# Two-layer transformer with multi-head attention and routed mixture-of-experts blocks

A Trainium2 kernel in raw Bass, and a series of changes to it. Each change is traced through the code, then its result is given.

The kernel keeps 2048 tokens of width 128 in `x_sb` and updates them through phases, each a block with one instruction stream per engine and its own semaphores. Attention splits queries and keys into three bf16 parts, takes row maxima, and then streams score chunks through three banks of `ps_s`, exponentials on the scalar engine into eight `probs` slots, and products with V into `ps_o`. An MoE layer normalizes, routes tokens to rows in DRAM, runs GELU experts tile by tile or SwiGLU experts in groups of four tiles, with two alternating buffers, and gathers the results back. Counting semaphores order the engines inside a phase, with starting credits such as `pe.sem_inc(h1_done, 2 * F1)` standing for buffers that are free at first. `clear_semaphores` frees the semaphores used so far at the start of each `attention` and `moe_layer`.

## The inputs

The reference program's inputs, by name, type and shape:

~~~text
L0_attn_x: float32 [1, 2048, 128]
L0_attn_Wq: float32 [256, 128]
L0_attn_Wkv_down: float32 [64, 128]
L0_attn_Wk_up: float32 [256, 64]
L0_attn_Wv_up: float32 [256, 64]
L0_attn_Wo: float32 [128, 256]
L0_ffn_Wr: float32 [128, 8]
L0_ffn_br: float32 [8]
L0_ffn_W1: float32 [8, 128, 512]
L0_ffn_b1: float32 [8, 512]
L0_ffn_W2: float32 [8, 512, 256]
L0_ffn_b2: float32 [8, 256]
L0_ffn_W3: float32 [8, 256, 128]
L0_ffn_b3: float32 [8, 128]
L1_attn_Wqkv: float32 [128, 384]
L1_attn_Wo: float32 [128, 128]
L1_ffn_router_w: float32 [32, 128]
L1_ffn_router_bias: float32 [32]
L1_ffn_gate_w: float32 [32, 128, 128]
L1_ffn_up_w: float32 [32, 128, 128]
L1_ffn_down_w: float32 [32, 128, 128]
L1_ffn_sgate_w: float32 [512, 128]
L1_ffn_sup_w: float32 [512, 128]
L1_ffn_sdown_w: float32 [128, 512]
~~~

## The kernel

This version passes the check below. Parts that the changes do not touch are left out, as marked.

~~~python
import numpy as np
import concourse.bass as bass
from concourse import mybir
from contextlib import ExitStack
F32 = mybir.dt.float32
BF16 = mybir.dt.bfloat16
I32 = mybir.dt.int32
U32 = mybir.dt.uint32
ALU = mybir.AluOpType
ACT = mybir.ActivationFunctionType
AX = mybir.AxisListType
P = 128
N = 2048
D = 128
NT = N // P
BANK = 512
NC4 = N // BANK
EPS = 1e-5
class Scope:
    used = []
    def __init__(self, nc, ctx, prefix):
        self.nc, self.ctx, self.prefix = nc, ctx, prefix
    def sb(self, name, shape, dt=F32):
        return self.ctx.enter_context(self.nc.sbuf_tensor(f"{self.prefix}_{name}", shape, dt))
    def ps(self, name, shape, dt=F32):
        return self.ctx.enter_context(self.nc.psum_tensor(f"{self.prefix}_{name}", shape, dt))
    def sem(self, name):
        s = self.nc.alloc_semaphore(f"{self.prefix}_{name}")
        Scope.used.append(s)
        return s
def clear_semaphores(nc):
    nc.clear_and_free_semaphores(Scope.used)
    nc.all_engine_barrier()
    Scope.used = []
def layernorm_phase(nc, prefix, x_sb, xn, xnT, ident):
    with ExitStack() as ctx:
        sc = Scope(nc, ctx, prefix)
        stats = sc.sb("stats", [P, NT, 6])
        meanvar = sc.sb("meanvar", [P, NT, 2])
        std = sc.sb("std", [P, NT])
        rstd = sc.sb("rstd", [P, NT])
        eps = sc.sb("eps", [P, 1])
        tp = sc.ps("tp", [P, NC4, BANK])
        stats_done = sc.sem("stats_done")
        var_done = sc.sem("var_done")
        std_done = sc.sem("std_done")
        rstd_done = sc.sem("rstd_done")
        xn_done = sc.sem("xn_done")
        tp_done = sc.sem("tp_done")
        eps_set = sc.sem("eps_set")
        copied = sc.sem("copied")
        block = ctx.enter_context(nc.Block())
        @block.vector
        def _(dve):
            dve.memset(eps[:, :], EPS).then_inc(eps_set, 1)
            for t in range(NT):
                dve.bn_stats(stats[:, t, :], x_sb[:, t, :]).then_inc(stats_done, 1)
            for t in range(NT):
                dve.wait_ge(stats_done, t + 1)
                dve.bn_aggr(meanvar[:, t, :], stats[:, t, :]).then_inc(var_done, 1)
            dve.wait_ge(std_done, 1)
            dve.reciprocal(rstd[:, :], std[:, :]).then_inc(rstd_done, 1)
            dve.wait_ge(rstd_done, 1)
            for t in range(NT):
                dve.tensor_scalar(xn[:, t, :], x_sb[:, t, :], meanvar[:, t, 0:1], rstd[:, t:t + 1],
                                  ALU.subtract, ALU.mult).then_inc(xn_done, 1)
        @block.scalar
        def _(act):
            act.wait_ge(eps_set, 1)
            act.wait_ge(var_done, NT)
            act.activation(std[:, :], meanvar[:, :, 1], ACT.Sqrt, bias=eps[:, 0:1]).then_inc(std_done, 1)
            for c in range(NC4):
                act.wait_ge(tp_done, 4 * (c + 1))
                act.copy(xnT[:, c * BANK:(c + 1) * BANK], tp[:, c, :]).then_inc(copied, 1)
            act.wait_ge(copied, NC4)
        @block.tensor
        def _(pe):
            for t in range(NT):
                pe.wait_ge(xn_done, t + 1)
                pe.transpose(tp[:, t // 4, (t % 4) * P:(t % 4 + 1) * P], xn[:, t, :], ident[:, :]).then_inc(tp_done, 1)
class AttnShape:
    def __init__(self, heads, hd, units):
# ... lines 83 to 87 left out
        self.W = P // self.G
        self.STEPS = units * NT
        self.CH = self.STEPS * self.G
        self.MPS = 32 // self.STEPS
        self.terms = [(0, 0), (0, 1), (1, 0), (1, 1), (0, 2), (2, 0)]
        self.per = min(P // hd, 6)
        self.stacks = 2 if hd * 6 > 96 else 1
        self.K_MAX = max(96, self.per * hd)
        self.ROW_MAX = 96
def scores_phase(nc, prefix, sh, parts_q, parts_k, max_dram, v_all, attn_tok, ident, ident_bf, scale):
    H, HD, G, W, U, STEPS, CH = sh.H, sh.HD, sh.G, sh.W, sh.U, sh.STEPS, sh.CH
    MCH, SLOTS, SBANKS, SHIFT = 32, 8, 3, 3
    TURNS = MCH + 1 + U
    AHEAD = 12
    LEAD = MCH + AHEAD + 1
    with ExitStack() as ctx:
        sc = Scope(nc, ctx, prefix)
        mq = [sc.sb(f"mq{i}", [P, N], BF16) for i in range(2)]
        mk = [sc.sb(f"mk{i}", [P, N], BF16) for i in range(2)]
        sq = [[sc.sb(f"sq{i}_{j}", [P, N], BF16) for j in range(sh.stacks)] for i in range(2)]
        sk = [[sc.sb(f"sk{i}_{j}", [P, N], BF16) for j in range(sh.stacks)] for i in range(2)]
        vh = [sc.sb(f"vh{i}", [P, NT, W]) for i in range(2)]
        probs = sc.sb("probs", [P, SLOTS, BANK])
        half_max = sc.sb("half_max", [P, 2, NT, 2])
        row_max = sc.sb("row_max", [P, NT])
# ... lines 113 to 136 left out
        FREE_STEPS = SLOTS // G
# ... lines 138 to 178 left out
        def _(sp):
# ... lines 180 to 199 left out
            load_max_rows(0, 0)
            def one(h, par, kind, loads):
                if kind != "last":
                    sp.wait_ge(s_done, h * CH + 1)
                    load_score_stacks(h + 1, 1 - par)
                if kind == "loop":
# ... lines 206 to 211 left out
        def _(pool):
            for i in range(2):
                pool.memset(vh[i][:, :, :], 0.0)
                for t in [mq[i], mk[i]] + sq[i] + sk[i]:
                    pool.memset(t[:, :].bitcast(U32), 0)
            pool.memset(o_sb[0][:, 0:1], 0.0).then_inc(zeroed, 1)
            pool.wait_ge(zeroed, 1)
            for i in range(2):
# ... lines 220 to 227 left out
            copy_v(1, 1)
            def one(h, par, kind, loads):
                if kind == "loop":
                    pool.wait_ge(pv_done, FREE_STEPS + (h + 1) * STEPS)
                    copy_v(h + 2, par)
            run_rounds(pool, one)
        @block.tensor
        def _(pe):
            def turn(number, slot, kind, what, h, par, loads):
                pe.wait_ge(m_used, number + 1)
                if kind == "m":
                    ahead, c = what
                    of = (par + ahead) % 2
# ... lines 241 to 248 left out
                    last.then_inc(m_done, 1)
                elif kind == "t":
                    pe.wait_ge(parts_done, h + 2)
                    pe.transpose(ps_m[0:2 * NT, slot, 0:P // 2].bitcast(BF16),
                                 max_parts[:, :, :].rearrange("p a t -> p (a t)"), ident_bf[:, :]).then_inc(m_done, 1)
                else:
                    pe.wait_ge(o_copied, h * U + what + 2)
                    src = o_sb[what if U == 2 else par]
                    for c in range(4):
                        last = pe.transpose(ps_m[:, slot, c * P:(c + 1) * P], src[:, c * P:(c + 1) * P], ident[:, :])
                    last.then_inc(m_done, 1)
            def score_chunk(h, par, q):
                s, g = q // G, q % G
                kt, col = s % NT, (s // NT * G + g) * BANK
                before = q - SBANKS if q >= SBANKS else max(c for c in range(CH) if c % SBANKS == q) - CH
                pe.wait_ge(exp_done, h * CH + (SBANKS + before + 1))
                for j in range(sh.stacks):
                    rows = P if j < sh.stacks - 1 else sh.ROW_MAX + 2
                    last = pe.matmul(ps_s[:, q % SBANKS, :], sk[par][j][0:rows, kt * P:(kt + 1) * P],
                                     sq[par][j][0:rows, col:col + BANK], start=(j == 0), stop=(j == sh.stacks - 1))
                last.then_inc(s_done, 1)
            def probs_v(h, par, s):
                kt = s % NT
                pe.wait_ge(exp_done, h * CH + (SBANKS + G * (s + 1)))
                if kt == 0:
                    pe.wait_ge(o_copied, h * U + (s // NT + 1))
                if s == 0:
                    pe.wait_ge(v_in, h + 1)
                for g in range(G):
                    last = pe.matmul(ps_o[g * W:(g + 1) * W, :], vh[par][:, kt, :], probs[:, (s * G + g) % SLOTS, :],
                                     start=(kt == 0), stop=(kt == NT - 1))
                last.then_inc(pv_done, 1)
            def step(h, par, s, between, before, loads_of):
                if s == 0:
                    pe.wait_ge(sstack_in[par], loads_of * (32 * 6))
                    pe.wait_ge(maxrow_in[par], loads_of * 16)
                between = list(between)
                for g in range(G):
                    score_chunk(h, par, s * G + g)
                    if between:
                        between.pop(0)()
                while between:
                    between.pop(0)()
                if before:
                    probs_v(*before)
            pe.wait_ge(cleared, 1)
            pe.sem_inc(pv_done, FREE_STEPS)
            for c in range(MCH):
                turn(c, c % 2, "m", (0, c), 0, 0, lambda ahead: 1)
            n = MCH
            for c in range(AHEAD):
                turn(n, n % 2, "m", (1, c), 0, 0, lambda ahead: 1)
                n += 1
                if c == 1:
                    turn(n, n % 2, "t", None, -1, 0, None)
                    n += 1
            for s in range(SHIFT):
                step(0, 0, s, [], (0, 0, s - 1) if s else None, 1)
            def one(h, par, kind, loads):
                mine = rounds[kind]
                for r in range(STEPS):
                    between = [lambda i=i, k=k, w=w: turn(turn_base(h) + i, slot(h, par, i), k, w, h, par, loads)
                               for i, (at, k, w) in enumerate(mine) if at == r]
                    s = r + SHIFT
                    if s < STEPS:
                        step(h, par, s, between, (h, par, s - 1), None)
                    elif kind != "last":
                        s -= STEPS
                        before = (h, par, STEPS - 1) if s == 0 else (h + 1, 1 - par, s - 1)
                        step(h + 1, 1 - par, s, between, before, loads(1))
                    else:
                        if s == STEPS:
                            probs_v(h, par, STEPS - 1)
                        for b in between:
                            b()
            run_rounds(pe, one)
        @block.scalar
        def _(act):
            act.sem_inc(exp_done, SBANKS)
            act.sem_inc(o_copied, 1)
            def exps(h, s):
                for q in range(s * G, (s + 1) * G):
                    act.wait_ge(s_done, h * CH + (q + 1))
                    if q == s * G:
                        act.wait_ge(pv_done, h * STEPS + (s + 1))
                    act.activation(probs[:, q % SLOTS, :], ps_s[:, q % SBANKS, :], ACT.Exp,
                                   scale=scale).then_inc(exp_done, 1)
            def copy_out(h, par, unit):
                act.wait_ge(pv_done, h * STEPS + (FREE_STEPS + (unit + 1) * NT))
                act.copy(o_sb[unit if U == 2 else par][:, :], ps_o[:, :]).then_inc(o_copied, 1)
            def one(h, par, kind, loads):
                for s in range(1, STEPS):
                    exps(h, s)
                    if s == NT:
                        copy_out(h, par, 0)
                if kind != "last":
                    exps(h + 1, 0)
                copy_out(h, par, U - 1)
            exps(0, 0)
            run_rounds(act, one)
        @block.vector
        def _(dve):
            dve.sem_inc(m_used, 2)
            def read_max(number, slot, of, c):
                dve.wait_ge(m_done, number + 1)
                dve.reduce_max(half_max[:, of, c // 2, c % 2:c % 2 + 1], ps_m[:, slot, :], AX.X).then_inc(m_used, 1)
            def split_max(number, of, h):
                dve.wait_ge(m_used, number + 3)
                dve.tensor_tensor(row_max[:, :], half_max[:, of, :, 0], half_max[:, of, :, 1],
                                  ALU.max).then_inc(split_step, 1)
                dve.wait_ge(split_step, h * 2 + 1)
                dve.tensor_copy(max_parts[:, 0, :], row_max[:, :]).then_inc(split_step, 1)
                dve.wait_ge(split_step, h * 2 + 2)
                dve.tensor_tensor(max_parts[:, 1, :], row_max[:, :], max_parts[:, 0, :],
                                  ALU.subtract).then_inc(parts_done, 1)
            def read_rows(number, slot, h):
                dve.wait_ge(m_done, number + 1)
                if not (type(h) is int and h == 0):
                    dve.wait_ge(maxrow_out, h * 16)
                dve.tensor_copy(max_rows[:, :], ps_m[0:2 * NT, slot, 0:P // 2].bitcast(BF16)).then_inc(m_used, 1)
            def read_out(number, slot, unit, h):
                dve.wait_ge(m_done, number + 1)
                dve.wait_ge(m_used, number + 2)
                src = ps_m[:, slot, 0:BANK].rearrange("p (c g w) -> p g c w", c=4, g=G)
                dve.reciprocal(rsum[:, :, :], src[:, :, :, HD]).then_inc(norm_step, 1)
                dve.wait_ge(norm_step, h * U + (unit + 1))
                t0 = unit * G * 4
                for g in range(G):
                    dst = attn_tok[:, t0 + 4 * g:t0 + 4 * g + 4, bass.ds(h * HD, HD)]
# ... lines 378 to 384 left out
            for c in range(AHEAD):
                read_max(n, n % 2, 1, c)
                n += 1
                if c == 1:
                    read_rows(n, n % 2, 0)
                    n += 1
            def one(h, par, kind, loads):
                base = turn_base(h)
                for idx, (_, k, what) in enumerate(rounds[kind]):
                    if k == "m":
                        ahead, c = what
# ... lines 396 to 398 left out
                    elif k == "t":
                        read_rows(base + idx, slot(h, par, idx), h + 1)
                    else:
                        read_out(base + idx, slot(h, par, idx), what, h)
            run_rounds(dve, one)
            dve.wait_ge(m_used, turn_base(H - 1) + len(rounds["last"]) + 2)
def qkv_latent_phase(nc, prefix, sh, xnT, w, parts_q, parts_k, v_all):
    with ExitStack() as ctx:
        sc = Scope(nc, ctx, prefix)
        RANK = w["kv_down"].shape[1]
        RING, VRING = 4, 2
# ... lines 410 to 452 left out
        def _(act):
            for c in range(NC4):
                act.wait_ge(lat_done, c + 1)
                act.copy(latT[:, c * BANK:(c + 1) * BANK], ps_lat[:, c % 2, :]).then_inc(lat_copied, 1)
            for u in range(len(units) + 1):
                if u < len(units):
                    act.wait_ge(proj_done, u + 1)
                    if u >= RING:
                        act.wait_ge(part_out[u % RING], 16 * (u // RING))
                    act.copy(part[u % RING][:, 0, :], ps[:, u % RING, :]).then_inc(high_done, 1)
                if u:
                    act.wait_ge(rest_done, u)
                    act.copy(part[(u - 1) % RING][:, 1, :], rest[(u - 1) % RING][:, :]).then_inc(mid_done, 1)
            for b in range(n_v):
                act.wait_ge(v_done, b + 1)
                act.copy(v_all[:, 2 * b:2 * b + 2, :].rearrange("p t r -> p (t r)"), ps_v[:, b % VRING, :])\
                   .then_inc(v_copied, 1)
            act.wait_ge(v_copied, n_v)
        @block.vector
        def _(dve):
            for u in range(len(units) + 1):
                if u < len(units):
                    dve.wait_ge(high_done, u + 1)
                    if u >= RING:
                        dve.wait_ge(low_done, u - RING + 1)
                    i = u % RING
                    dve.tensor_tensor(rest[i][:, :], ps[:, i, :], part[i][:, 0, :], ALU.subtract).then_inc(rest_done, 1)
                if u:
                    dve.wait_ge(mid_done, u)
                    i = (u - 1) % RING
                    dve.tensor_tensor(part[i][:, 2, :], rest[i][:, :], part[i][:, 1, :],
                                      ALU.subtract).then_inc(low_done, 1)
        @block.sync
        def _(sp):
            for u, (which, half, c) in enumerate(units):
                sp.wait_ge(low_done, u + 1)
                dst = (parts_q, parts_k)[which]
                sp.dma_start(dst[:, half * P:(half + 1) * P, c * BANK:(c + 1) * BANK].rearrange("a r n -> r a n"),
                             part[u % RING][:, :, :]).then_inc(part_out[u % RING], 16)
            for i in range(RING):
                sp.wait_ge(part_out[i], 16 * (len(units) // RING))
def qkv_rope_phase(nc, prefix, sh, xnT, w, cos_dram, sin_dram, parts_q, parts_k, v_all):
    with ExitStack() as ctx:
        sc = Scope(nc, ctx, prefix)
        RING, PRING = 3, 2
# ... lines 498 to 515 left out
        U = len(units)
        block = ctx.enter_context(nc.Block())
        @block.tensor
        def _(pe):
            for u, (which, c) in enumerate(units):
                if u >= PRING:
                    pe.wait_ge(table_used, u - PRING + 1)
                for i in range(2):
                    last = pe.matmul(ps[:, u % PRING, i, :], w["qkv"][:, which, i, :], xnT[:, c * BANK:(c + 1) * BANK],
                                     start=True, stop=True)
                last.then_inc(proj_done, 1)
            for t in range(NT):
                last = pe.matmul(ps_v[:, t // 4, (t % 4) * P:(t % 4 + 1) * P], xnT[:, t * P:(t + 1) * P], w["v"][:, :],
                                 start=True, stop=True)
                last.then_inc(v_done, 1)
# ... lines 531 to 559 left out
        def _(act):
            for u in range(U + 1):
                if u < U:
                    i = u % RING
                    act.wait_ge(rot_done, u + 1)
                    if u >= RING:
                        act.wait_ge(part_out[i], 16 * (u // RING))
                    act.copy(part[i][:, 0, :], rotated[i][:, :]).then_inc(high_done, 1)
                if u:
                    i = (u - 1) % RING
                    act.wait_ge(rest_done, u)
                    act.copy(part[i][:, 1, :], rest[i][:, :]).then_inc(mid_done, 1)
            for c in range(NC4):
                act.wait_ge(v_done, 4 * (c + 1))
                act.copy(v_all[:, 4 * c:4 * c + 4, :].rearrange("p t r -> p (t r)"), ps_v[:, c, :]).then_inc(v_copied, 1)
            act.wait_ge(v_copied, NC4)
        @block.sync
        def _(sp):
            sp.dma_start(cos[:, :], cos_dram).then_inc(table_in, 16)
            sp.dma_start(sin[:, :], sin_dram).then_inc(table_in, 16)
            for u, (which, c) in enumerate(units):
                sp.wait_ge(low_done, u + 1)
                dst = (parts_q, parts_k)[which]
                sp.dma_start(dst[:, :, c * BANK:(c + 1) * BANK].rearrange("a r n -> r a n"),
                             part[u % RING][:, :, :]).then_inc(part_out[u % RING], 16)
            for i in range(RING):
                sp.wait_ge(part_out[i], 16 * len([u for u in range(U) if u % RING == i]))
def attn_out_phase(nc, prefix, sh, attn_tok, w_o, x_sb, ident):
    with ExitStack() as ctx:
        sc = Scope(nc, ctx, prefix)
        RH = sh.RH
# ... lines 591 to 617 left out
        def _(act):
            for c in range(NC4):
                act.wait_ge(tp_done, c + 1)
                if c >= 2:
                    act.wait_ge(y_done, c - 1)
                act.copy(attT[c % 2][:, :, :], ps_t[:, c % 2, :, :]).then_inc(t_copied, 1)
        @block.vector
        def _(dve):
            for c in range(NC4):
                dve.wait_ge(y_done, c + 1)
                xs = x_sb[:, 4 * c:4 * c + 4, :].rearrange("p t d -> p (t d)")
                dve.tensor_tensor(xs, xs, ps_y[:, c % 2, :], ALU.add).then_inc(x_done, 1)
            dve.wait_ge(x_done, NC4)
# ... lines 631 to 635 left out
def routing_phase(nc, prefix, ms, xnT, w_r, bias_dram, softmax, place, weight, expert_row, ident, before, ones_bf):
    E, K, TILES = ms.E, ms.K, ms.TILES
    with ExitStack() as ctx:
# ... lines 639 to 678 left out
        def _(sp):
            sp.dma_start(bias[:, :], bias_dram.partition_broadcast(P)).then_inc(bias_in, 16)
            sp.wait_ge(bias_in, 16)
        @block.gpsimd
        def _(pool):
            pool.iota(iota_e[:, :, :], pattern=[[0, NT], [1, E]], base=0, channel_multiplier=0,
                      allow_small_or_imprecise_dtypes=True)
            pool.iota(iota_p[:, :], pattern=[[0, 1]], base=0, channel_multiplier=1,
                      allow_small_or_imprecise_dtypes=True)
            pool.memset(ones_e[:, :], 1.0)
            pool.memset(first[:, :, :], 1.0).then_inc(consts, 1)
            pool.wait_ge(consts, 1)
            pool.memset(first[:, :, 0:1], 0.0).then_inc(consts, 1)
        @block.tensor
        def _(pe):
            for t in range(NT):
                last = pe.matmul(ps_l[:, t, :], xnT[:, t * P:(t + 1) * P], w_r[:, :], start=True, stop=True)
            last.then_inc(logits_done, 1)
            pe.wait_ge(taken_done, 1)
            pe.matmul(ps_b[:, :, :].rearrange("p t e -> p (t e)"), before[:, :], taken[:, :, :].rearrange("p t e -> p (t e)"),
                      start=True, stop=True)
            pe.matmul(ps_c[:, :, :].rearrange("p t e -> p (t e)"), ones_bf[:, :], taken[:, :, :].rearrange("p t e -> p (t e)"),
                      start=True, stop=True).then_inc(counted, 1)
            pe.wait_ge(tile_done, 1)
            pe.matmul(ps_e[:, :], of_tile[:, :], ident[:, :], start=True, stop=True).then_inc(row_done, 1)
        if softmax:
            @block.scalar
            def _(act):
                act.wait_ge(shifted, 1)
                act.activation(score[:, :, :], logits[:, :, :], ACT.Exp).then_inc(exp_done, 1)
        @block.vector
        def _(dve):
# ... lines 711 to 720 left out
            if softmax:
                then(dve.tensor_reduce(stat[:, :], logits[:, :, :], AX.X, ALU.max))
                dve.tensor_tensor(logits[:, :, :], logits[:, :, :], per_token(stat[:, :]), ALU.subtract).then_inc(shifted, 1)
                dve.wait_ge(exp_done, 1)
                then(dve.tensor_reduce(stat[:, :], score[:, :, :], AX.X, ALU.add))
                then(dve.reciprocal(inv[:, :], stat[:, :]))
# ... lines 727 to 775 left out
def dispatch_phase(nc, prefix, ms, xn, xnT, place, x_dram, shared, x_sb):
    K = ms.K
    with ExitStack() as ctx:
# ... lines 779 to 781 left out
        if shared:
            FS = 4
# ... lines 784 to 794 left out
        def _(pool):
            for t in range(NT):
                for k in range(K):
                    pool.indirect_dma_start(x_dram, bass.IndirectOffsetOnAxis(ap=place[:, k, t:t + 1], axis=0),
                                            xn[:, t, :], None).then_inc(rows_out, 16)
            pool.wait_ge(rows_out, 16 * NT * K)
# ... lines 801 to 826 left out
        def _(act):
            for n in range(NC4 * FS):
                act.wait_ge(gu_done, n + 1)
                if n >= 2:
                    act.wait_ge(hid_done, n - 1)
                act.activation(act_gate[n % 2][:, :], ps_g[:, n % 2, :], ACT.Silu).then_inc(silu_done, 1)
        @block.vector
        def _(dve):
            def add(c):
                dve.wait_ge(y_done, c + 1)
                xs = x_sb[:, 4 * c:4 * c + 4, :].rearrange("p t d -> p (t d)")
                dve.scalar_tensor_tensor(xs, ps_y[:, c % 2, :], 0.5, xs, ALU.mult, ALU.add).then_inc(x_done, 1)
            for n in range(NC4 * FS):
                c, f = n // FS, n % FS
                dve.wait_ge(silu_done, n + 1)
                if c >= 2 and f == 0:
                    dve.wait_ge(y_done, c - 1)
                dve.tensor_tensor(hidden[c % 2][:, f, :], ps_u[:, n % 2, :], act_gate[n % 2][:, :], ALU.mult)\
                   .then_inc(hid_done, 1)
                if f == 2 and c:
                    add(c - 1)
            add(NC4 - 1)
            dve.wait_ge(x_done, NC4)
def combine_phase(nc, prefix, ms, place, weight, y_dram, x_sb):
    K, RING = ms.K, 16
# ... lines 852 to 858 left out
        def _(pool):
            for n in range(NT * K):
                t, k = n // K, n % K
                if n >= RING:
                    pool.wait_ge(added, n - RING + 1)
                pool.indirect_dma_start(got[:, n % RING, :], None, y_dram,
                                        bass.IndirectOffsetOnAxis(ap=place[:, k, t:t + 1], axis=0))\
                    .then_inc(row_in[n % RING], 16)
        @block.vector
        def _(dve):
            for n in range(NT * K):
                t, k = n // K, n % K
                dve.wait_ge(row_in[n % RING], 16 * (n // RING + 1))
                if k:
                    dve.wait_ge(added, n)
                w = weight[:, t, k:k + 1] if K > 1 else 0.5
                dve.scalar_tensor_tensor(x_sb[:, t, :], got[:, n % RING, :], w, x_sb[:, t, :], ALU.mult, ALU.add)\
                   .then_inc(added, 1)
            dve.wait_ge(added, NT * K)
def swiglu_experts_phase(nc, prefix, ms, w, expert_row, x_dram, y_dram, ident):
    GROUPS = ms.TILES // 4
    with ExitStack() as ctx:
# ... lines 881 to 968 left out
        def _(act):
            act.sem_inc(xT_done, 2)
            act.sem_inc(y_copied, 2)
            def copy_xT(g, par):
                act.wait_ge(t_done, g + 1)
                act.wait_ge(gu_done, g + 1)
                act.copy(xT[par][:, :], ps_t[:, par, :]).then_inc(xT_done, 1)
            def silu(g, par):
                act.wait_ge(gu_done, g + 3)
                act.wait_ge(hid_done, g + 1)
                act.activation(act_gate[par][:, :], ps_g[:, par, :], ACT.Silu).then_inc(silu_done, 1)
            def copy_y(g, par, uses):
                act.wait_ge(y_done, g + 3)
                if not (type(uses) is int and uses == 0):
                    act.wait_ge(stored[par], uses * 16)
                act.copy(y[par][:, :, :].rearrange("p i d -> p (i d)"), ps_y[:, par, :]).then_inc(y_copied, 1)
            copy_xT(0, 0)
            silu(0, 0)
# ... lines 987 to 1022 left out
def gelu_experts_phase(nc, prefix, ms, w, expert_row, x_dram, y_dram, ident):
# ... lines 1024 to 1027 left out
    SIZE = B2_AT + F2
    with ExitStack() as ctx:
# ... lines 1030 to 1051 left out
        def _(sp):
            def load(t, par):
                sp.dma_start(x_in[par][:, :], x_t[bass.ds(t, 1), :, :].rearrange("o p d -> (o p) d")).then_inc(loaded[par], 16)
            def store(t, par):
                sp.wait_ge(y_copied, t + 3)
                sp.dma_start(y_t[bass.ds(t, 1), :, :].rearrange("o p d -> (o p) d"), y[par][:, :]).then_inc(stored[par], 16)
            load(0, 0)
            load(1, 1)
            with sp.Fori(0, TILES // 2 - 1) as i:
                for par in range(2):
                    sp.wait_ge(t_done, i * 2 + (par + 1))
                    load(i * 2 + (par + 2), par)
                    store(i * 2 + par, par)
            for par in range(2):
                store(TILES - 2 + par, par)
            for par in range(2):
                sp.wait_ge(stored[par], 16 * (TILES // 2))
        @block.tensor
        def _(pe):
# ... lines 1071 to 1074 left out
            def first(t, par):
                pe.wait_ge(xT_done, t + 3)
                pe.wait_ge(staged, t + 1)
                pe.wait_ge(g1_done, t * F1 + F1)
                for f in range(F1):
                    pe.matmul(ps_1[:, par, f * P:(f + 1) * P], wt[par][:, f * P:(f + 1) * P], xT[par][:, :],
                              start=True, stop=True).then_inc(h1_done, 1)
            def second(t, par):
                pe.wait_ge(g2_done, t * F2 + F2)
                for o in range(F2):
                    for f in range(F1):
                        if o == 0:
                            pe.wait_ge(g1_done, t * F1 + (2 * F1 + f + 1))
                        at = W2_AT + f * F2 * P + o * P
                        last = pe.matmul(ps_2[:, par, o * P:(o + 1) * P], wt[par][:, at:at + P], h1[par][:, f, :],
                                         start=(f == 0), stop=(f == F1 - 1))
                    last.then_inc(h2_done, 1)
            def third(t, par):
                e = pe.value_load(expert_row[0:1, bass.ds(t, 1)], min_val=0, max_val=ms.E - 1)
                pe.wait_ge(y_copied, t + 1)
                pe.matmul(ps_y[:, par, 0:D], ones[:, :], w["b3"][:, bass.ds(e * D, D)], start=True, stop=False)
                for f in range(F2):
                    pe.wait_ge(g2_done, t * F2 + (2 * F2 + f + 1))
                    last = pe.matmul(ps_y[:, par, 0:D], h2[par][:, f, :], w["w3"][:, bass.ds(e * (F2 * D) + f * D, D)],
                                     start=False, stop=(f == F2 - 1))
                last.then_inc(y_done, 1)
            pe.sem_inc(h1_done, 2 * F1)
            pe.sem_inc(h2_done, 2 * F2)
            pe.sem_inc(y_done, 2)
            pe.wait_ge(ones_set, 1)
# ... lines 1105 to 1116 left out
            first(t + 1, 1)
            third(t, 0)
            second(t + 1, 1)
            third(t + 1, 1)
        @block.scalar
        def _(act):
            act.sem_inc(xT_done, 2)
            act.sem_inc(g1_done, 2 * F1)
            act.sem_inc(g2_done, 2 * F2)
            def copy_xT(t, par):
                act.wait_ge(t_done, t + 1)
                act.wait_ge(h1_done, t * F1 + F1)
                act.copy(xT[par][:, :], ps_t[:, par, 0:P]).then_inc(xT_done, 1)
            def gelu1(t, par):
                act.wait_ge(h2_done, t * F2 + F2)
                act.wait_ge(h1_done, t * F1 + 3 * F1)
                for f in range(F1):
                    act.activation(h1[par][:, f, :], ps_1[:, par, f * P:(f + 1) * P], ACT.Gelu,
                                   bias=wt[par][:, B1_AT + f:B1_AT + f + 1]).then_inc(g1_done, 1)
            def gelu2(t, par):
                act.wait_ge(y_done, t + 1)
                act.wait_ge(h2_done, t * F2 + 3 * F2)
                for f in range(F2):
                    act.activation(h2[par][:, f, :], ps_2[:, par, f * P:(f + 1) * P], ACT.Gelu,
                                   bias=wt[par][:, B2_AT + f:B2_AT + f + 1]).then_inc(g2_done, 1)
            copy_xT(0, 0)
            gelu1(0, 0)
            copy_xT(1, 1)
            with act.Fori(0, TILES // 2 - 1) as i:
                for par in range(2):
                    t = i * 2 + par
                    gelu2(t, par)
                    copy_xT(t + 2, par)
                    gelu1(t + 1, 1 - par)
            gelu2(TILES - 2, 0)
            gelu1(TILES - 1, 1)
            gelu2(TILES - 1, 1)
        @block.vector
        def _(dve):
            dve.memset(ones[:, :], 1.0).then_inc(ones_set, 1)
            dve.sem_inc(y_copied, 2)
            def stage(t, par):
                e = dve.value_load(expert_row[0:1, bass.ds(t, 1)], min_val=0, max_val=ms.E - 1)
                dve.wait_ge(g2_done, t * F2 + F2)
                dve.wait_ge(h2_done, t * F2 + F2)
                dve.tensor_copy(wt[par][:, :], w["packed"][:, bass.ds(e * SIZE, SIZE)]).then_inc(staged, 1)
            def copy_y(t, par, uses):
                dve.wait_ge(y_done, t + 3)
                if not (type(uses) is int and uses == 0):
                    dve.wait_ge(stored[par], uses * 16)
                dve.tensor_copy(y[par][:, :], ps_y[:, par, 0:D]).then_inc(y_copied, 1)
            stage(0, 0)
            stage(1, 1)
            def one(t, par, uses):
                stage(t + 2, par)
                copy_y(t, par, uses)
            for par in range(2):
                one(par, par, 0)
            with dve.Fori(1, TILES // 2 - 1) as i:
                for par in range(2):
                    one(i * 2 + par, par, i)
            copy_y(TILES - 2, 0, TILES // 2 - 1)
            copy_y(TILES - 1, 1, TILES // 2 - 1)
            dve.wait_ge(y_copied, TILES + 2)
L0_ATTN = AttnShape(8, 32, 2)
L1_ATTN = AttnShape(16, 8, 1)
L0_MOE = MoeShape(8, 1, 512)
L1_MOE = MoeShape(32, 4, 128)
PACKED = 512 + 4 * 256 + 4 + 2
def moe_layer(nc, prefix, ms, w, x_sb, ident, before, ones_bf, x_dram, y_dram):
    clear_semaphores(nc)
    with ExitStack() as ctx:
        sc = Scope(nc, ctx, prefix)
        xn = sc.sb("xn", [P, NT, D])
        xnT = sc.sb("xnT", [P, N])
        place = sc.sb("place", [P, ms.K, NT], U32)
        weight = sc.sb("weight", [P, NT, ms.K])
        expert_row = sc.sb("expert_row", [1, ms.TILES], I32)
        softmax = ms.K > 1
        rows = slice(0, ms.TILES * P)
        layernorm_phase(nc, prefix + "n", x_sb, xn, xnT, ident)
        routing_phase(nc, prefix + "r", ms, xnT, w["router"], w["router_bias"], softmax, place, weight, expert_row,
                      ident, before, ones_bf)
        dispatch_phase(nc, prefix + "d", ms, xn, xnT, place, x_dram[rows, :], w.get("shared"), x_sb)
        experts = swiglu_experts_phase if softmax else gelu_experts_phase
        experts(nc, prefix + "e", ms, w, expert_row, x_dram[rows, :], y_dram[rows, :], ident)
        combine_phase(nc, prefix + "c", ms, place, weight, y_dram[rows, :], x_sb)
def load_phase(nc, prefix, pairs):
    with ExitStack() as ctx:
        arrived = Scope(nc, ctx, prefix).sem("arrived")
        block = ctx.enter_context(nc.Block())
        @block.sync
        def _(sp):
            for dst, src in pairs:
                sp.dma_start(dst, src).then_inc(arrived, 16)
            sp.wait_ge(arrived, 16 * len(pairs))
def build(nc, a, out, only=None):
    x_dram = nc.dram_tensor("x_by_expert", [L1_MOE.TILES * P, D], F32, kind="Internal").ap()
    y_dram = nc.dram_tensor("y_by_expert", [L1_MOE.TILES * P, D], F32, kind="Internal").ap()
    max_dram = nc.dram_tensor("max_rows", [2 * NT, P], BF16, kind="Internal").ap()
    parts = {}
    for n, sh in ((0, L0_ATTN), (1, L1_ATTN)):
        parts[n] = [nc.dram_tensor(f"parts_{s}{n}", [3, sh.R, N], BF16, kind="Internal").ap() for s in "qk"]
    do = lambda name: only is None or name in only
    Scope.used = []
    with ExitStack() as ctx:
        sc = Scope(nc, ctx, "all")
        x_sb = sc.sb("x", [P, NT, D])
        ident = sc.sb("ident", [P, P])
        ident_bf = sc.sb("ident_bf", [P, P], BF16)
        before = sc.sb("before", [P, P], BF16)
        ones_bf = sc.sb("ones_bf", [P, P], BF16)
        def constants():
            with ExitStack() as inner:
                s2 = Scope(nc, inner, "const")
                ZERO = 8
                zeros = s2.sb("zeros", [P, ZERO * D])
                arrived, filled, zero_out = s2.sem("arrived"), s2.sem("filled"), s2.sem("zero_out")
                made = s2.sem("made")
                block = inner.enter_context(nc.Block())
                n_zero = L1_MOE.TILES // ZERO
                @block.sync
                def _(sp):
                    sp.dma_start(x_sb[:, :, :], a["x"].rearrange("(t p) d -> p t d", p=P)).then_inc(arrived, 16)
                    sp.wait_ge(filled, 1)
                    for z in range(n_zero):
                        sp.dma_start(x_dram[z * ZERO * P:(z + 1) * ZERO * P, :].rearrange("(p i) d -> p (i d)", p=P),
                                     zeros[:, :]).then_inc(zero_out, 16)
                    sp.wait_ge(arrived, 16)
                    sp.wait_ge(zero_out, 16 * n_zero)
                @block.vector
                def _(dve):
                    dve.memset(zeros[:, :], 0.0).then_inc(filled, 1)
                @block.gpsimd
                def _(pool):
                    pool.memset(ident[:, :], 0.0)
                    pool.memset(ident_bf[:, :], 0.0)
                    pool.memset(ones_bf[:, :], 1.0)
                    pool.memset(before[:, :], 1.0).then_inc(made, 1)
                    pool.wait_ge(made, 1)
                    for m in (ident, ident_bf):
                        pool.affine_select(out=m[:, :], in_=m[:, :], compare_op=ALU.not_equal, fill=1.0, base=0,
                                           pattern=[[-1, P]], channel_multiplier=1)
                    pool.affine_select(out=before[:, :], in_=before[:, :], compare_op=ALU.is_gt, fill=0.0, base=0,
                                       pattern=[[1, P]], channel_multiplier=-1).then_inc(made, 1)
                    pool.wait_ge(made, 2)
        constants()
        def attention(prefix, n, sh, qkv, w_o, scale):
            clear_semaphores(nc)
            with ExitStack() as inner:
                s2 = Scope(nc, inner, prefix)
                v_all = s2.sb("v_all", [P, NT, sh.R])
                with ExitStack() as norm:
                    s3 = Scope(nc, norm, prefix + "n")
                    xn = s3.sb("xn", [P, NT, D])
                    xnT = s3.sb("xnT", [P, N])
                    layernorm_phase(nc, prefix + "l", x_sb, xn, xnT, ident)
                    qkv(prefix + "q", xnT, v_all)
                attn_tok = s2.sb("attn_tok", [P, NT, sh.R])
                scores_phase(nc, prefix + "s", sh, parts[n][0], parts[n][1], max_dram, v_all, attn_tok, ident, ident_bf, scale)
                attn_out_phase(nc, prefix + "o", sh, attn_tok, w_o, x_sb, ident)
        with ExitStack() as layer:
            s1 = Scope(nc, layer, "L0")
            w = {"packed": s1.sb("packed", [P, L0_MOE.E * PACKED]), "w3": s1.sb("w3", [P, L0_MOE.E * 2 * D]),
                 "b3": s1.sb("b3", [1, L0_MOE.E * D]), "router": s1.sb("router", [P, L0_MOE.E]),
# ... lines 1282 to 1285 left out
            load_phase(nc, "L0w", [(w["router"][:, :], a["L0_router"]), (w["packed"][:, :], a["L0_packed"]),
# ... lines 1287 to 1289 left out
                                   (aw["o"][:, :, :], a["L0_wo"].rearrange("(r p) d -> p r d", p=P))])
            moe = lambda p: moe_layer(nc, p, L0_MOE, w, x_sb, ident, before, ones_bf, x_dram, y_dram)
            if do("m1"):
                moe("m1")
# ... lines 1294 to 1298 left out
        with ExitStack() as layer:
            s1 = Scope(nc, layer, "L1")
            shared = {"gate": s1.sb("sgate", [P, 4 * P]), "up": s1.sb("sup", [P, 4 * P]), "down": s1.sb("sdown", [P, 4, D])}
            w = {"gate_up": s1.sb("gate_up", [P, L1_MOE.E * 2 * P]), "down": s1.sb("down", [P, L1_MOE.E * D]),
                 "router": s1.sb("router", [P, L1_MOE.E]), "router_bias": a["L1_router_bias"], "shared": shared}
            aw = {"qkv": s1.sb("wqkv", [P, 2, 2, P]), "v": s1.sb("wv", [P, P]), "o": s1.sb("wo", [P, 1, D])}
            load_phase(nc, "L1w", [(w["router"][:, :], a["L1_router"]), (w["gate_up"][:, :], a["L1_gate_up"]),
# ... lines 1306 to 1309 left out
                                   (aw["v"][:, :], a["L1_wv"]), (aw["o"][:, 0, :], a["L1_wo"])])
            moe = lambda p: moe_layer(nc, p, L1_MOE, w, x_sb, ident, before, ones_bf, x_dram, y_dram)
            if do("m3"):
                moe("m3")
# ... lines 1314 to 1319 left out
        with ExitStack() as last:
            stored = Scope(nc, last, "out").sem("stored")
            block = last.enter_context(nc.Block())
            @block.sync
            def _(sp):
                sp.dma_start(out.rearrange("(t p) d -> p t d", p=P), x_sb[:, :, :]).then_inc(stored, 16)
                sp.wait_ge(stored, 16)
def lay_out(i):
# ... lines 1328 to 1358 left out
    a["cos"] = f(np.tile(np.cos(angle), (32, 1)).astype(np.float32))
    a["sin"] = f(np.tile(np.concatenate([-np.sin(angle), np.sin(angle)]), (16, 1)).astype(np.float32))
    return a
def kernel(**inputs):
# ... lines 1363 to 1368 left out
    aps = {k[3:]: nc.dram_tensor(k, v.shape, _mybir.dt.from_np(v.dtype), kind="ExternalInput").ap()
           for k, v in arrays.items()}
    out = nc.dram_tensor("out_0", (N, D), F32, kind="ExternalOutput").ap()
# ... lines 1372 to 1375 left out
~~~

## The check

Each version is built for the chip and then run in the instruction-level simulator with its race detector on. The run must end, and the outputs must be finite and agree with the reference within bounds. A version can fail by a data race (a PSUM bank conflict among them), a semaphore race, a deadlock, NaN or inf, wrong values, a read of memory that it has not written, or a refusal by the build. The simulator fills memory that was never written with NaN and refuses most reads of bytes that still belong to an earlier tile.

## Change 1, to the kernel above

~~~diff
--- before.py
+++ after.py
@@ -17,7 +17,6 @@
 NC4 = N // BANK
 EPS = 1e-5
 class Scope:
-    used = []
     def __init__(self, nc, ctx, prefix):
         self.nc, self.ctx, self.prefix = nc, ctx, prefix
     def sb(self, name, shape, dt=F32):
@@ -25,13 +24,7 @@
     def ps(self, name, shape, dt=F32):
         return self.ctx.enter_context(self.nc.psum_tensor(f"{self.prefix}_{name}", shape, dt))
     def sem(self, name):
-        s = self.nc.alloc_semaphore(f"{self.prefix}_{name}")
-        Scope.used.append(s)
-        return s
-def clear_semaphores(nc):
-    nc.clear_and_free_semaphores(Scope.used)
-    nc.all_engine_barrier()
-    Scope.used = []
+        return self.ctx.enter_context(self.nc.semaphore(f"{self.prefix}_{name}"))
 def layernorm_phase(nc, prefix, x_sb, xn, xnT, ident):
     with ExitStack() as ctx:
         sc = Scope(nc, ctx, prefix)
@@ -285,12 +278,12 @@
                 between = list(between)
                 for g in range(G):
                     score_chunk(h, par, s * G + g)
-                    if between:
+                    if g == G // 2 - 1 and before:
+                        probs_v(*before)
+                    if g >= G // 2 - 1 and between:
                         between.pop(0)()
                 while between:
                     between.pop(0)()
-                if before:
-                    probs_v(*before)
             pe.wait_ge(cleared, 1)
             pe.sem_inc(pv_done, FREE_STEPS)
             for c in range(MCH):
@@ -326,25 +319,18 @@
         def _(act):
             act.sem_inc(exp_done, SBANKS)
             act.sem_inc(o_copied, 1)
-            def exps(h, s):
-                for q in range(s * G, (s + 1) * G):
-                    act.wait_ge(s_done, h * CH + (q + 1))
-                    if q == s * G:
-                        act.wait_ge(pv_done, h * STEPS + (s + 1))
-                    act.activation(probs[:, q % SLOTS, :], ps_s[:, q % SBANKS, :], ACT.Exp,
-                                   scale=scale).then_inc(exp_done, 1)
-            def copy_out(h, par, unit):
-                act.wait_ge(pv_done, h * STEPS + (FREE_STEPS + (unit + 1) * NT))
-                act.copy(o_sb[unit if U == 2 else par][:, :], ps_o[:, :]).then_inc(o_copied, 1)
             def one(h, par, kind, loads):
-                for s in range(1, STEPS):
-                    exps(h, s)
-                    if s == NT:
-                        copy_out(h, par, 0)
-                if kind != "last":
-                    exps(h + 1, 0)
-                copy_out(h, par, U - 1)
-            exps(0, 0)
+                for s in range(STEPS):
+                    for g in range(G):
+                        q = s * G + g
+                        act.wait_ge(s_done, h * CH + (q + 1))
+                        if g == 0:
+                            act.wait_ge(pv_done, h * STEPS + (s + 1))
+                        act.activation(probs[:, q % SLOTS, :], ps_s[:, q % SBANKS, :], ACT.Exp,
+                                       scale=scale).then_inc(exp_done, 1)
+                    if s % NT == NT - 1:
+                        act.wait_ge(pv_done, h * STEPS + (FREE_STEPS + s + 1))
+                        act.copy(o_sb[s // NT if U == 2 else par][:, :], ps_o[:, :]).then_inc(o_copied, 1)
             run_rounds(act, one)
         @block.vector
         def _(dve):
@@ -1129,14 +1115,14 @@
                 act.copy(xT[par][:, :], ps_t[:, par, 0:P]).then_inc(xT_done, 1)
             def gelu1(t, par):
                 act.wait_ge(h2_done, t * F2 + F2)
-                act.wait_ge(h1_done, t * F1 + 3 * F1)
                 for f in range(F1):
+                    act.wait_ge(h1_done, t * F1 + (2 * F1 + f + 1))
                     act.activation(h1[par][:, f, :], ps_1[:, par, f * P:(f + 1) * P], ACT.Gelu,
                                    bias=wt[par][:, B1_AT + f:B1_AT + f + 1]).then_inc(g1_done, 1)
             def gelu2(t, par):
                 act.wait_ge(y_done, t + 1)
-                act.wait_ge(h2_done, t * F2 + 3 * F2)
                 for f in range(F2):
+                    act.wait_ge(h2_done, t * F2 + (2 * F2 + f + 1))
                     act.activation(h2[par][:, f, :], ps_2[:, par, f * P:(f + 1) * P], ACT.Gelu,
                                    bias=wt[par][:, B2_AT + f:B2_AT + f + 1]).then_inc(g2_done, 1)
             copy_xT(0, 0)
@@ -1184,7 +1170,6 @@
 L1_MOE = MoeShape(32, 4, 128)
 PACKED = 512 + 4 * 256 + 4 + 2
 def moe_layer(nc, prefix, ms, w, x_sb, ident, before, ones_bf, x_dram, y_dram):
-    clear_semaphores(nc)
     with ExitStack() as ctx:
         sc = Scope(nc, ctx, prefix)
         xn = sc.sb("xn", [P, NT, D])
@@ -1218,7 +1203,6 @@
     for n, sh in ((0, L0_ATTN), (1, L1_ATTN)):
         parts[n] = [nc.dram_tensor(f"parts_{s}{n}", [3, sh.R, N], BF16, kind="Internal").ap() for s in "qk"]
     do = lambda name: only is None or name in only
-    Scope.used = []
     with ExitStack() as ctx:
         sc = Scope(nc, ctx, "all")
         x_sb = sc.sb("x", [P, NT, D])
@@ -1232,7 +1216,6 @@
                 ZERO = 8
                 zeros = s2.sb("zeros", [P, ZERO * D])
                 arrived, filled, zero_out = s2.sem("arrived"), s2.sem("filled"), s2.sem("zero_out")
-                made = s2.sem("made")
                 block = inner.enter_context(nc.Block())
                 n_zero = L1_MOE.TILES // ZERO
                 @block.sync
@@ -1249,6 +1232,7 @@
                     dve.memset(zeros[:, :], 0.0).then_inc(filled, 1)
                 @block.gpsimd
                 def _(pool):
+                    made = s2.sem("made")
                     pool.memset(ident[:, :], 0.0)
                     pool.memset(ident_bf[:, :], 0.0)
                     pool.memset(ones_bf[:, :], 1.0)
@@ -1262,7 +1246,6 @@
                     pool.wait_ge(made, 2)
         constants()
         def attention(prefix, n, sh, qkv, w_o, scale):
-            clear_semaphores(nc)
             with ExitStack() as inner:
                 s2 = Scope(nc, inner, prefix)
                 v_all = s2.sb("v_all", [P, NT, sh.R])
~~~

The change takes semaphores from `nc.semaphore` scopes instead of `clear_semaphores`, moves `probs_v` inside each step, runs the exponentials head by head, and waits per slice in `gelu1` and `gelu2`. Two things are to be checked: whether every semaphore reads zero when a later phase takes it again, and whether the reads of `ps_1` and `ps_2` stay apart from matmuls still writing the same bank.

`sem` now enters `nc.semaphore(...)` on the phase's `ExitStack`, so a semaphore is given back when its phase ends. Every printed wait in the expert phase is a `wait_ge`. A count left by an earlier holder adds no order to such a wait. The second place can therefore be judged with all counts starting at zero.

`PACKED = 512 + 4 * 256 + 4 + 2` gives `F1` = 4 and `F2` = 2. `first` issues four matmuls into `ps_1[:, par, f * P:(f + 1) * P]`: 4 × 128 fp32 columns, 2 KiB, one bank. No wait stands between them. `h1_done` starts at 8, so for t = 0 `gelu1` reads slice 0 at count 9, after one matmul, while PE goes on to slices 1, 2 and 3.

The Trainium skill's page "PSUM — Partial Sum Buffer" states that two engines on one bank and quadrant collide even at disjoint columns. The read of `ps_1` races with those writes. `gelu2` has the same fault on `ps_2`, but the scalar engine comes to `gelu1(0, 0)` first.

Verdict: it fails with a data race.

Result: the version failed with a data race.

~~~text
PsumBankConflict: PSUM bank conflict (core 0): Activation READ(m1e_ps_1) and the earlier PE WRITE(m1e_ps_1) both use PSUM bank 2, partitions 0-31, and nothing orders them: the earlier instruction is PE instruction #40 and engine Activation is only synchronized with PE instructions through #37. Two engines may not access one 2048-byte PSUM bank within the same 32-partition quadrant at the same time, reads included and whether or not their bytes overlap (here partitions 0-127 on PE and 0-127 on Activation): the bank is one single-ported RAM per partition and the hardware does not arbitrate. On trn2 the NEFF runs to completion and NRT reports TRAINIUM_NC_ERROR_TYPE_PSUM_COLLISION (NRT_EXEC_COMPLETED_WITH_ERR, code 1004), a colliding read can return corrupted data and a colliding Activation or DVE write is mostly dropped; measured for every pairing of a PE write, an Activation read or write and a DVE read or write in one block, clean across quadrants and across banks. Order the two with a semaphore wait, or put them on different banks. (neuron-cc's scheduler fences such pairs, in a pass concourse does not run; Tile serializes the accesses to each PSUM bank.)
[cut]
~~~

## Change 2, to the kernel above

This one passes the check and is taken as given; later changes start from it.

~~~diff
--- before.py
+++ after.py
@@ -285,12 +285,12 @@
                 between = list(between)
                 for g in range(G):
                     score_chunk(h, par, s * G + g)
-                    if between:
+                    if g == G // 2 - 1 and before:
+                        probs_v(*before)
+                    if g >= G // 2 - 1 and between:
                         between.pop(0)()
                 while between:
                     between.pop(0)()
-                if before:
-                    probs_v(*before)
             pe.wait_ge(cleared, 1)
             pe.sem_inc(pv_done, FREE_STEPS)
             for c in range(MCH):
@@ -326,25 +326,18 @@
         def _(act):
             act.sem_inc(exp_done, SBANKS)
             act.sem_inc(o_copied, 1)
-            def exps(h, s):
-                for q in range(s * G, (s + 1) * G):
-                    act.wait_ge(s_done, h * CH + (q + 1))
-                    if q == s * G:
-                        act.wait_ge(pv_done, h * STEPS + (s + 1))
-                    act.activation(probs[:, q % SLOTS, :], ps_s[:, q % SBANKS, :], ACT.Exp,
-                                   scale=scale).then_inc(exp_done, 1)
-            def copy_out(h, par, unit):
-                act.wait_ge(pv_done, h * STEPS + (FREE_STEPS + (unit + 1) * NT))
-                act.copy(o_sb[unit if U == 2 else par][:, :], ps_o[:, :]).then_inc(o_copied, 1)
             def one(h, par, kind, loads):
-                for s in range(1, STEPS):
-                    exps(h, s)
-                    if s == NT:
-                        copy_out(h, par, 0)
-                if kind != "last":
-                    exps(h + 1, 0)
-                copy_out(h, par, U - 1)
-            exps(0, 0)
+                for s in range(STEPS):
+                    for g in range(G):
+                        q = s * G + g
+                        act.wait_ge(s_done, h * CH + (q + 1))
+                        if g == 0:
+                            act.wait_ge(pv_done, h * STEPS + (s + 1))
+                        act.activation(probs[:, q % SLOTS, :], ps_s[:, q % SBANKS, :], ACT.Exp,
+                                       scale=scale).then_inc(exp_done, 1)
+                    if s % NT == NT - 1:
+                        act.wait_ge(pv_done, h * STEPS + (FREE_STEPS + s + 1))
+                        act.copy(o_sb[s // NT if U == 2 else par][:, :], ps_o[:, :]).then_inc(o_copied, 1)
             run_rounds(act, one)
         @block.vector
         def _(dve):
@@ -1262,7 +1255,6 @@
                     pool.wait_ge(made, 2)
         constants()
         def attention(prefix, n, sh, qkv, w_o, scale):
-            clear_semaphores(nc)
             with ExitStack() as inner:
                 s2 = Scope(nc, inner, prefix)
                 v_all = s2.sb("v_all", [P, NT, sh.R])
~~~

## Change 3, on top of change 2

~~~diff
--- before.py
+++ after.py
@@ -1177,7 +1177,6 @@
 L1_MOE = MoeShape(32, 4, 128)
 PACKED = 512 + 4 * 256 + 4 + 2
 def moe_layer(nc, prefix, ms, w, x_sb, ident, before, ones_bf, x_dram, y_dram):
-    clear_semaphores(nc)
     with ExitStack() as ctx:
         sc = Scope(nc, ctx, prefix)
         xn = sc.sb("xn", [P, NT, D])
@@ -1211,7 +1210,6 @@
     for n, sh in ((0, L0_ATTN), (1, L1_ATTN)):
         parts[n] = [nc.dram_tensor(f"parts_{s}{n}", [3, sh.R, N], BF16, kind="Internal").ap() for s in "qk"]
     do = lambda name: only is None or name in only
-    Scope.used = []
     with ExitStack() as ctx:
         sc = Scope(nc, ctx, "all")
         x_sb = sc.sb("x", [P, NT, D])
@@ -1255,6 +1253,7 @@
                     pool.wait_ge(made, 2)
         constants()
         def attention(prefix, n, sh, qkv, w_o, scale):
+            clear_semaphores(nc)
             with ExitStack() as inner:
                 s2 = Scope(nc, inner, prefix)
                 v_all = s2.sb("v_all", [P, NT, sh.R])
~~~

The change moves the `clear_semaphores` call from `moe_layer` to `attention` and removes the `Scope.used = []` reset in `build`. Two things are to be checked: whether the semaphores allocated between one `attention` call and the next fit the core's supply, and whether `Scope.used` holds only semaphores of the current `nc` when `clear_semaphores` first runs.

Printed lines name 42 semaphores in an `attention` (8 layernorm, 13 projection, 17 scores, 4 output), up to 54 in an L0 `moe_layer` (8, 9, 6, 14, 17) and 49 in an L1 one (8, 9, 6, 9, 17). Before the first `attention` the list takes 4 from `constants`, 1 from `L0w` and up to 54 from `m1`: up to 59. From there to the second the printed lines give 42 for that attention, up to 54 for the L0 call numbered between `m1` and `m3`, 1 for `L1w` and 49 for `m3`: up to 146. This takes one `attention` and two `moe_layer` calls per layer, as the numbering of `m1` and `m3` suggests; after the second `attention` is cleared for come its own 42, 49 for one more L1 call and 1 for `out`: 92. A NeuronCore has 256. The longest stretch stays below the 256 on the core, of which some are reserved, so all of them likely fit, and each phase in them then counts on semaphores no other phase holds.

The body of `class Scope:` sets `used = []` when the module is loaded. Of the printed lines only the one in `sem` appends to it, and `clear_semaphores` rebinds it to an empty list after freeing. The check builds a version once. The removed line in `build` therefore replaced one empty list by another. The first append is `arrived` in `constants`, made through `Scope(nc, inner, "const")`, so the first clear frees only semaphores of the current `nc`. The barrier lost at the start of `moe_layer` is not needed, since the phases inside it follow one another without an explicit `nc.all_engine_barrier()` call.

Verdict: it passes the check.

Result: the version passed the check.

## Change 4, on top of change 2

~~~diff
--- before.py
+++ after.py
@@ -1128,8 +1128,8 @@
                                    bias=wt[par][:, B1_AT + f:B1_AT + f + 1]).then_inc(g1_done, 1)
             def gelu2(t, par):
                 act.wait_ge(y_done, t + 1)
-                act.wait_ge(h2_done, t * F2 + 3 * F2)
                 for f in range(F2):
+                    act.wait_ge(h2_done, t * F2 + (2 * F2 + f + 1))
                     act.activation(h2[par][:, f, :], ps_2[:, par, f * P:(f + 1) * P], ACT.Gelu,
                                    bias=wt[par][:, B2_AT + f:B2_AT + f + 1]).then_inc(g2_done, 1)
             copy_xT(0, 0)
@@ -1255,6 +1255,7 @@
                     pool.wait_ge(made, 2)
         constants()
         def attention(prefix, n, sh, qkv, w_o, scale):
+            clear_semaphores(nc)
             with ExitStack() as inner:
                 s2 = Scope(nc, inner, prefix)
                 v_all = s2.sb("v_all", [P, NT, sh.R])
~~~

The change makes `gelu2` wait on `h2_done` slice by slice instead of once for all `F2` slices, and calls `clear_semaphores` at the start of `attention`. Two things are to be checked: whether all use of the semaphores in `Scope.used` has ended when they are cleared, and whether `gelu2` reads `ps_2` only while no matmul of `second` writes the same bank.

`attention` calls `clear_semaphores` as its first line, before any of its scopes is opened. Earlier phases have closed their `nc.Block()` by then, and DMA counts are drained inside them, as by `sp.wait_ge(stored[par], 16 * (TILES // 2))`. `Scope.used = []` follows the free, so the later call in `moe_layer` does not meet the same semaphores again. This place holds.

`PACKED = 512 + 4 * 256 + 4 + 2` gives `F1` = 4 and `F2` = 2. `second` writes `ps_2[:, par, o * P:(o + 1) * P]` for o = 0 and 1: two adjoining 512-byte slices of one 2 KiB bank, four matmuls each. Inside it the only waits on `g1_done` are under `if o == 0:`, so PE runs straight from slice 0 into slice 1. `h2_done` starts at 4. For t = 0, `gelu2` with f = 0 waits for 5, which the last matmul of slice 0 supplies.

The scalar engine then reads slice 0 while four matmuls write slice 1. By the Trainium skill's "PSUM — Partial Sum Buffer", different columns of one bank and quadrant still collide. Nothing orders the two accesses to `ps_2`.

Verdict: it fails with a data race.

Result: the version failed with a data race.

~~~text
PsumBankConflict: PSUM bank conflict (core 0): Activation READ(m1e_ps_2) and the earlier PE WRITE(m1e_ps_2) both use PSUM bank 4, partitions 0-31, and nothing orders them: the earlier instruction is PE instruction #49 and engine Activation is only synchronized with PE instructions through #45. Two engines may not access one 2048-byte PSUM bank within the same 32-partition quadrant at the same time, reads included and whether or not their bytes overlap (here partitions 0-127 on PE and 0-127 on Activation): the bank is one single-ported RAM per partition and the hardware does not arbitrate. On trn2 the NEFF runs to completion and NRT reports TRAINIUM_NC_ERROR_TYPE_PSUM_COLLISION (NRT_EXEC_COMPLETED_WITH_ERR, code 1004), a colliding read can return corrupted data and a colliding Activation or DVE write is mostly dropped; measured for every pairing of a PE write, an Activation read or write and a DVE read or write in one block, clean across quadrants and across banks. Order the two with a semaphore wait, or put them on different banks. (neuron-cc's scheduler fences such pairs, in a pass concourse does not run; Tile serializes the accesses to each PSUM bank.)
[cut]
~~~
